# A change to a kernel

A Trainium2 kernel in Tile. Each change is traced through the code before it is run; then its result is given, and at the end why.

## The inputs

From the reference program:

~~~python
kernel_name = 'mk_gnn_ffn_d1_gnn_r8_b6500b'
def setup_inputs(seed: int=0):
    np.random.seed(seed)
    _w = jnp.asarray
    def _rec_inputs():
        import jax
        import jax.numpy as jnp
        _gk = jax.random.key(seed)
        x = -0.0002928 + 1 * jax.random.normal(jax.random.fold_in(_gk, 1), (2048, 256), jnp.float32)
        _s = jax.random.randint(jax.random.fold_in(_gk, 2), (32768,), 0, 2048, jnp.int32)
        _d = jax.random.randint(jax.random.fold_in(_gk, 3), (32768,), 0, 2048, jnp.int32)
        _loop = jnp.arange(2048, dtype=jnp.int32)
        src = jnp.concatenate([_s, _d, _loop])
        dst = jnp.concatenate([_d, _s, _loop])
        _o = jnp.argsort(dst, stable=True)
        src = src[_o]
        dst = dst[_o]
        edge_weight = 0.000469736 + 0.999927 * jax.random.normal(jax.random.fold_in(_gk, 12), (67584,), jnp.float32)
        node_vec1 = jax.random.uniform(jax.random.fold_in(_gk, 13), (2048, 1), jnp.float32, 0.0, 1)
        return (x, src, dst, edge_weight, node_vec1)
    x, src, dst, edge_weight, node_vec1 = _rec_inputs()
    def _L0_gnn_setup():
        import jax, jax.numpy as jnp
        import numpy as np
        IN_FEATURES = 2048
        OUT_FEATURES = 2048
        NNZ = 125000
        BATCH = 256
        key = jax.random.key(seed)
        k1, k2, k3 = jax.random.split(key, 3)
        x = jax.random.normal(k1, (IN_FEATURES, BATCH), dtype=jnp.float32)
        values = jax.random.normal(k2, (NNZ,), dtype=jnp.float32)
        indices = jax.random.randint(k3, (2, NNZ), 0, OUT_FEATURES, dtype=jnp.int64)
        bias = jnp.zeros((OUT_FEATURES, 1), dtype=jnp.float32)
        return {'x': x, 'values': values, 'indices': indices, 'bias': bias}
    _L0_gnn_all = _L0_gnn_setup()
    _L0_gnn_in = {k: v for k, v in _L0_gnn_all.items() if k in ()}
    del _L0_gnn_all
    def _L0_ffn_setup():
        import jax, jax.numpy as jnp
        import numpy as np
        TOP_K = 2
        LN_EPS = 1e-05
        key = jax.random.key(seed)
        ks = jax.random.split(key, 8)
        B, S, D, E, H = (16, 1024, 256, 8, 1024)
        x = jax.random.normal(ks[0], (B, S, D), dtype=jnp.float32)
        Wr = jax.random.normal(ks[1], (D, E), dtype=jnp.float32) * 0.1
        br = jnp.zeros((E,), dtype=jnp.float32)
        ln_g = jnp.ones((E, D), dtype=jnp.float32)
        ln_b = jnp.zeros((E, D), dtype=jnp.float32)
        W1 = jax.random.normal(ks[2], (E, D, H), dtype=jnp.float32) * (1.0 / np.sqrt(D))
        b1 = jnp.zeros((E, H), dtype=jnp.float32)
        W2 = jax.random.normal(ks[3], (E, H, D), dtype=jnp.float32) * (1.0 / np.sqrt(H))
        b2 = jnp.zeros((E, D), dtype=jnp.float32)
        return {'x': x, 'Wr': Wr, 'br': br, 'ln_g': ln_g, 'ln_b': ln_b, 'W1': W1, 'b1': b1, 'W2': W2, 'b2': b2}
    _L0_ffn_all = _L0_ffn_setup()
    _L0_ffn_in = {k: v for k, v in _L0_ffn_all.items() if k in ('Wr', 'br', 'ln_g', 'ln_b', 'W1', 'b1', 'W2', 'b2')}
    del _L0_ffn_all
    return {'x': x, 'src': src, 'dst': dst, 'edge_weight': edge_weight, 'node_vec1': node_vec1, 'L0_ffn_Wr': _L0_ffn_in['Wr'], 'L0_ffn_br': _L0_ffn_in['br'], 'L0_ffn_ln_g': _L0_ffn_in['ln_g'], 'L0_ffn_ln_b': _L0_ffn_in['ln_b'], 'L0_ffn_W1': _L0_ffn_in['W1'], 'L0_ffn_b1': _L0_ffn_in['b1'], 'L0_ffn_W2': _L0_ffn_in['W2'], 'L0_ffn_b2': _L0_ffn_in['b2']}
~~~

## The kernel

This version passes the check below. Parts that the changes do not touch are left out, as marked.

~~~python
from contextlib import ExitStack
import concourse.bass as bass
import concourse.tile as tile
from concourse import mybir
from concourse._compat import with_exitstack
from concourse.bass import ds
from concourse.masks import make_identity
F32 = mybir.dt.float32
BF16 = mybir.dt.bfloat16
F16 = mybir.dt.float16
I32 = mybir.dt.int32
AF = mybir.ActivationFunctionType
OP = mybir.AluOpType
AX = mybir.AxisListType
PSUM = bass.MemoryType.PSUM
DRAM = bass.MemoryType.DRAM
WAITS = mybir.DependencyInfo(mybir.DependencyClass.Sync, mybir.DependencyReason.DATA)
P = 128
EPS = 1e-5
@with_exitstack
def kernel_body(
    ctx: ExitStack,
    tc: tile.TileContext,
    x: bass.AP,
    src: bass.AP,
    dst: bass.AP,
    edge_weight: bass.AP,
    node_vec1: bass.AP,
    Wr: bass.AP,
    br: bass.AP,
    ln_g: bass.AP,
    ln_b: bass.AP,
    W1: bass.AP,
    b1: bass.AP,
    W2: bass.AP,
    b2: bass.AP,
    out: bass.AP,
):
    nc = tc.nc
    N, D = x.shape
    NE, _, H = W1.shape
    E = src.shape[0]
    NB = N // P
    EJ = E // P
    KD = D // P
    KH = H // P
    GC = 2
    NG = N // GC
    GQ = NG // P
    KW = P // GC
    LO = 64
# ... lines 52 to 59 stand in the diff
    NF = (2 * N // P + NE - 1) // TT
    NU = NF + NE
    DX = D + NE
    RW = D + 4
    AHEAD = 2
    EARLY = 3
    consts = ctx.enter_context(tc.tile_pool(name="consts", bufs=1))
    small = ctx.enter_context(tc.tile_pool(name="small", bufs=2))
# ... lines 68 to 98 stand in the diff
    nc.gpsimd.iota(jp, pattern=[[1, P]], base=0, channel_multiplier=-1)
    before = consts.tile([P, P], BF16, name="before")
    nc.vector.tensor_scalar(before, jp, 0.0, None, op0=OP.is_gt)
    ones = consts.tile([P, P], F32, name="ones")
# ... lines 103 to 113 stand in the diff
    nc.gpsimd.iota(tok1, pattern=[[P, NB], [0, 4]], base=1, channel_multiplier=1,
                   allow_small_or_imprecise_dtypes=True)
    spare_r = consts.tile([P, TT], F32, name="spare_r")
    nc.gpsimd.iota(spare_r, pattern=[[P, TT]], base=N, channel_multiplier=1,
                   allow_small_or_imprecise_dtypes=True)
    seen = consts.tile([P, NE], F32, name="seen")
    nc.gpsimd.iota(seen, pattern=[[NB, NE]], base=0, channel_multiplier=0,
                   allow_small_or_imprecise_dtypes=True)
    lists = consts.tile([P, P], F32, name="lists")
    slot_e = consts.tile([P, NU], F32, name="slot_e")
    tile_0 = consts.tile([P, TT, NU], F32, name="tile_0")
    slot_i = consts.tile([1, NU + 2], I32, name="slot_i")
# ... lines 126 to 131 stand in the diff
    iota_b = consts.tile([P, P], BF16, name="iota_b")
    nc.vector.tensor_copy(iota_b, iota_p)
    iota_h = consts.tile([P, P], F16, name="iota_h")
    nc.vector.tensor_copy(iota_h, iota_p)
    iota_1 = consts.tile([P, HI], BF16, name="iota_1")
# ... lines 137 to 172 stand in the diff
    n_d = find.tile([P, GQ, GC], F32, name="n_d")
    half = find.tile([P, GQ, GC], F32, name="half")
# ... lines 175 to 192 stand in the diff
            out=runs[q],
            out_offset=None,
            in_=one_d(dst),
            in_offset=bass.IndirectOffsetOnAxis(ap=base_i[:, q:q + 1], axis=0),
# ... lines 197 to 221 stand in the diff
        nc.vector.tensor_scalar(half[:, q, :], n_d[:, q, :], 0.5, None, op0=OP.mult)
# ... lines 223 to 228 stand in the diff
            nc.vector.bn_aggr(mv[:, b, :], bn[:, b, :])
    prep = pool("prep", 2)
    keys = pool("keys", 3)
# ... lines 232 to 240 stand in the diff
    parts = {}
    def keys_of(q):
        s_i, _ = wins[q]
        away = prep.tile([P, GC, KW], F32, name="away")
        for j in range(GC):
            nc.scalar.activation(away[:, j, :], mid_k, AF.Abs, bias=centre[:, q, j:j + 1],
                                 scale=1.0)
        h_i = prep.tile([P, P], I32, name="h_i")
        nc.vector.tensor_scalar(h_i, s_i, 6, None, op0=OP.arith_shift_right)
        h_1 = prep.tile([P, P], F32, name="h_1")
        nc.scalar.activation(h_1, h_i, AF.Identity, bias=1.0, scale=1.0)
        f = prep.tile([P, 2, P], F32, name="f")
        nc.vector.scalar_tensor_tensor(f[:, 0, :], h_i, -float(LO), s_i, op0=OP.mult, op1=OP.add)
        for j in range(GC):
            nc.vector.scalar_tensor_tensor(f[:, 1, j * KW:(j + 1) * KW], away[:, j, :],
                                           half[:, q, j:j + 1], h_1[:, j * KW:(j + 1) * KW],
                                           op0=OP.is_lt, op1=OP.mult)
        return f
    def turn_keys(q, f):
        pk = ps_k.tile([P, 3, P], F32, name="pk")
# ... lines 261 to 315 stand in the diff
            nc.tensor.matmul(pa[:, :DX], acs[c].rearrange("p h l -> p (h l)")[:, b * P:(b + 1) * P],
                             xn_sb[:, c, :], start=(c == group_of[g][0]),
                             stop=(c == group_of[g][-1]))
# ... lines 319 to 357 stand in the diff
            for b in range(2):
                for k in range(KD):
                    nc.tensor.transpose(pt[:, KD * b + k, :],
                                        acc[:, b0 + b, k * P:(k + 1) * P], ident)
            xTs[b0] = rowsp.tile([P, 2 * KD, P], F32, name="xT", bufs=4)
            nc.scalar.copy(xTs[b0], pt)
        def weigh_x(b0):
            pl = ps_s.tile([P, 512], F32, name="py1")
            for b in range(4):
                for k in range(KD):
                    nc.tensor.matmul(pl[:, b * NE:(b + 1) * NE],
                                     xTs[b0 + b // 2 * 2][:, KD * (b % 2) + k, :],
                                     wc[:, k, :], start=(k == 0), stop=(k == KD - 1))
            nc.scalar.copy(acc[:, b0:b0 + 4, D:],
                           pl[:, :4 * NE].rearrange("p (b e) -> p b e", e=NE))
        def turn_columns():
            tr = ps_k.tile([P, 3, P], F32, name="pk").rearrange("p a b -> p (a b)")
            nt = NE * KH + 2 * NE * KD + NB
            cols = consts.tile([P, nt], F32, name="cols")
            o = 0
            for rows in (b1_rows, g_rows, be_rows, nv_rows):
                m = rows.shape[0]
                nc.tensor.transpose(tr[:, o:o + m], rows, ident[:m, :m])
                o += m
            for k in range(KD):
                nc.tensor.matmul(tr[:, nt:nt + NE], ones, wr_sb[:, k, :], start=(k == 0),
                                 stop=(k == KD - 1))
            nc.scalar.copy(cols, tr[:, :nt])
            wc = consts.tile([P, KD, NE], F32, name="wc")
            nc.vector.scalar_tensor_tensor(
                wc, tr[:, None, nt:nt + NE].to_broadcast([P, KD, NE]), -1.0 / D, wr_sb,
                op0=OP.mult, op1=OP.add)
            return cols, wc
        def spread_columns():
            by_e = consts.tile([P, NE, KH + 2 * KD], F32, name="by_e")
            o = 0
            for lo, m in ((0, KH), (KH, KD), (KH + KD, KD)):
                nc.vector.tensor_copy(by_e[:, :, lo:lo + m],
# ... lines 396 to 487 stand in the diff
                                               op1=OP.subtract)
                nc.sync.dma_start(xr_d[N:, :].rearrange("(t p) c -> p t c", p=P),
                                  none[:, None, :].to_broadcast([P, TT, RW]))
                nc.sync.dma_start(y_d[N:, :].rearrange("(t p) d -> p t d", p=P),
                                  none[:, None, :D].to_broadcast([P, TT, D]))
            if n == NH - 3:
                used = small.tile([P, 2], F32, name="used", bufs=1)
                falls = find.tile([P, EJ], BF16, name="falls")
                nc.vector.scalar_tensor_tensor(falls, rows_d[:, 1:], 1.0, rows_d[:, :EJ],
                                               op0=OP.mult, op1=OP.is_lt,
                                               accum_out=used[:, 1:2])
                nc.vector.tensor_reduce(used[:, 0:1], used_q, AX.XY, OP.add)
                nc.vector.scalar_tensor_tensor(used[:, 0:1], used[:, 1:2], -float(2 * E),
                                               used[:, 0:1], op0=OP.mult, op1=OP.add)
                used_i = small.tile([1, 1], I32, name="used_i", bufs=1)
# ... lines 503 to 508 stand in the diff
        skip_runtime_bounds_check_because="a count of edges",
    )
    xn_d = dram.tile([N, DX], F32, name="xn_d")
    with tc.If(n_used < E):
        nc.sync.dma_start(xn_d.rearrange("(b p) d -> p b d", p=P), xn_sb)
        nc.sync.dma_start(acc[:, :, :D], xv)
        for b in range(NB):
            nc.vector.tensor_scalar(acc[:, b, :D], acc[:, b, :D], nv_c[:, b:b + 1], None,
                                    op0=OP.add)
        nc.vector.tensor_tensor(acc[:, :, D:], xn_sb[:, :, D:],
                                sd[:, :, None].to_broadcast([P, NB, NE]), OP.mult)
        for c in group_of[last_g]:
            nc.vector.memset(acs[c], 0.0)
        by_tile = lambda t: t.rearrange("(t p o) -> t p o", p=P, o=1)
        with tc.tile_pool(name="any", bufs=2) as anyp, tc.tile_pool(
            name="ps_any", bufs=2, space=PSUM
        ) as ps_any:
            off = anyp.tile([P, NB], F32, name="off", bufs=1)
            nc.gpsimd.iota(off, pattern=[[-P, NB]], base=0, channel_multiplier=0,
                           allow_small_or_imprecise_dtypes=True)
            with tc.For_i(0, E // P, 1) as t:
                cells = []
                for name, a, dt in (("s_t", src, I32), ("d_t", dst, I32),
                                    ("w_t", edge_weight, F32)):
                    cell = anyp.tile([P, 1], dt, name=name)
                    nc.sync.dma_start(cell, by_tile(a)[ds(t, 1)].rearrange("t p o -> (t p) o"))
                    cells.append(cell)
                s_t, d_t, w_t = cells
                g = anyp.tile([P, DX], F32, name="g")
                nc.gpsimd.indirect_dma_start(
                    out=g,
                    out_offset=None,
                    in_=xn_d[:, :],
                    in_offset=bass.IndirectOffsetOnAxis(ap=d_t, axis=0),
                )
                s_f = anyp.tile([P, 1], F32, name="s_f")
                nc.vector.tensor_copy(s_f, s_t)
                s_b = anyp.tile([P, NB], F32, name="s_b")
                nc.vector.tensor_scalar(s_b, off, s_f, None, op0=OP.add)
                for b in range(NB):
                    hot = anyp.tile([P, P], F32, name="hot")
                    nc.vector.tensor_scalar(hot, iota_p, s_b[:, b:b + 1], w_t, op0=OP.is_equal,
                                            op1=OP.mult)
                    ps = ps_any.tile([P, DX], F32, name="ps")
                    nc.tensor.matmul(ps, hot, g, start=True, stop=True)
                    nc.vector.tensor_add(acc[:, b, :], acc[:, b, :], ps)
    right = lambda name, bufs, **k: ctx.enter_context(
        tc.tile_pool(name=name, bufs=bufs, side="right", reuse_waits="tile", **k))
# ... lines 557 to 559 left out
    ps_x = ctx.enter_context(tc.tile_pool(name="ps_x", bufs=1, side="right", space=PSUM))
    ps_r = ctx.enter_context(tc.tile_pool(name="ps_r", bufs=1, side="right", space=PSUM))
    route_s = ctx.enter_context(ExitStack())
    route = route_s.enter_context(
        tc.tile_pool(name="route", bufs=2, side="right", reuse_waits="tile"))
    def new_set(pool, i, n=TT):
        return (
            pool.tile([P, n, RW], F32, name=f"xs{i}"),
            pool.tile([P, KD, H], F32, name=f"w1_{i}"),
            pool.tile([P, KH, D], F32, name=f"w2_{i}"),
            pool.tile([P, KH + 2 * KD], F32, name=f"ec{i}"),
# ... lines 571 to 594 left out
    with tc.manual_schedule(engines=ALL - {ET.Pool}):
# ... lines 596 to 599 left out
        def square(b):
            sq = route.tile([P, D], F32, name="sq")
            nc.scalar.activation(sq, acc[:, b, :D], AF.Square, bias=less_m[:, b:b + 1], scale=1.0,
                                 accum_out=squares[:, b:b + 1])
# ... lines 604 to 607 left out
        def roots(s):
            s["sd"] = sd2 = route.tile([P, 2, s["n"]], F32, name=f"sd2{s['i']}", bufs=1)
# ... lines 610 to 612 left out
        def scales(s):
            b0 = s["b"]
            s["r"] = r = route.tile([P, 2, s["n"]], F32, name=f"r{s['i']}", bufs=1)
            nc.vector.reciprocal(r, s["sd"])
            ms = route.tile([P, s["n"]], F32, name=f"ms{s['i']}", bufs=1)
            nc.vector.tensor_mul(ms, less_m[:, b0:b0 + s["n"]], r[:, 1, :])
            s["rec"] = rec = route.tile([P, s["n"], RW], F32, name=f"rec{s['i']}", bufs=1)
            for j in range(s["n"]):
                nc.scalar.activation(rec[:, j, :D], acc[:, b0 + j, :D], AF.Identity,
                                     bias=ms[:, j:j + 1], scale=r[:, 1, j:j + 1])
# ... lines 623 to 665 left out
            nc.tensor.matmul(s["all"], ones_b, s["seen_t"], start=True, stop=True)
# ... lines 667 to 746 left out
        def slots(ps):
# ... lines 748 to 754 left out
            tiles = route.tile([P, NE + 1], F32, name="tiles", bufs=1)
# ... lines 756 to 772 left out
            spans = ((0, slice(0, NF)), (1, slice(NF, NU)))
# ... lines 774 to 795 left out
        nc.gpsimd.iota(tile_0[:, :, :NF], pattern=[[1, TT], [TT, NF]], base=0,
                       channel_multiplier=0, allow_small_or_imprecise_dtypes=True)
        nc.gpsimd.iota(tile_0[:, :, NF:], pattern=[[1, TT], [1, NE]], base=0,
                       channel_multiplier=0, allow_small_or_imprecise_dtypes=True)
        over = route.tile([P, NE], F32, name="over", bufs=1)
        nc.gpsimd.iota(over, pattern=[[-N, NE]], base=P - 1, channel_multiplier=0,
                       allow_small_or_imprecise_dtypes=True)
        enough = route.tile([P, NE], F32, name="enough", bufs=1)
        nc.gpsimd.iota(enough, pattern=[[N, NE]], base=TS, channel_multiplier=0,
                       allow_small_or_imprecise_dtypes=True)
# ... lines 806 to 808 left out
        nc.gpsimd.iota(place1, pattern=[[1, TS]], base=1, channel_multiplier=0,
                       allow_small_or_imprecise_dtypes=True)
        chosen = route.tile([P, NA, TS], F32, name="chosen", bufs=1)
        def get_weights(s, e1, e2, e3, e4):
            xs, w1, w2, ec, b2r = sets[s.set]
# ... lines 814 to 817 left out
        def get_rows(s, into=None, rows=None, n=N + TS):
            for t in range(s.n):
                nc.gpsimd.indirect_dma_start(
                    out=(sets[s.set][0] if into is None else into)[:, t, :],
                    out_offset=None,
                    in_=(xr_d if rows is None else rows)[:n, :],
                    in_offset=bass.IndirectOffsetOnAxis(ap=tos[s.to][:, t:t + 1], axis=0),
# ... lines 825 to 889 left out
                py = ps_y.tile([P, D], F32, name="py")
# ... lines 891 to 932 left out
        late = [dense(last_g, b) for b in range(2)]
# ... lines 934 to 980 left out
        _, offs = nc.values_load_multi_w_load_instructions(
            slot_i[0:1, :NU], engines=[mybir.EngineType.SP], min_val=0, max_val=NE - 1,
            skip_runtime_bounds_check_because="a count of at most NE - 1 ends",
        )
# ... lines 985 to 989 left out
        more_w = ctx.enter_context(tc.tile_pool(name="more_w", bufs=1, reuse_waits="tile"))
# ... lines 991 to 998 left out
    _, (n_whole, n_half) = nc.values_load_multi_w_load_instructions(
        slot_i[0:1, NU:NU + 2], min_val=0, max_val=NF,
        skip_runtime_bounds_check_because="the sums of the experts' slots",
    )
    at = lambda ss, i: ss[i] if i < len(ss) else None
# ... lines 1004 to 1025 left out
def kernel(**inputs):
# ... lines 1027 to 1031 left out
    for name in _INS:
        a = np.ascontiguousarray(inputs[name])
        arrays[f"in_{name}"] = a
        args.append(nc.dram_tensor(f"in_{name}", a.shape, mybir.dt.from_np(a.dtype),
                                   kind="ExternalInput").ap())
    args.append(nc.dram_tensor("out_0", (2048, 256), F32, kind="ExternalOutput").ap())
# ... lines 1038 to 1041 left out
~~~

## The check

Each version is built for the chip and then run in the instruction-level simulator with its race detector on. The run must end, and the outputs must be finite and agree with the reference within bounds. A version can fail by a data race, a semaphore race, a deadlock, NaN or inf, wrong values, a read of memory that it has not written, or a refusal by the build. The simulator fills memory that was never written with NaN and refuses most reads of bytes that still belong to an earlier tile. Tile gives a tile its slot at its first write; tiles of one tag take their slots in the order in which the code first writes them, while other ready work may be reordered; a deadlock over slots is found when the kernel is built.

## Change 1, to the kernel above

~~~diff
--- before.py
+++ after.py
@@ -52,8 +52,14 @@
     HI = N // LO
     GH = P // 4
     GM = GH // 4
-    RUN = EJ + P
-    GROUPS = (1, 1, 2, 2, 2, 2, 2, 2, 2)
+    EH = EJ // 2
+    RUN = EH + P
+    STEP = E // NG
+    BACK = 4 * STEP
+    RUN_0 = 2 * BACK + P
+    LAG = 4
+    QUOTA = 8
+    GROUPS = (1, 1, 2, 4, 4, 4)
     TS = 256
     TT = TS // P
     SURE = (2 * N // P - NE) // TT
@@ -68,31 +74,64 @@
     dram = ctx.enter_context(tc.tile_pool(name="dram", bufs=1, space=DRAM))
     gnn = ctx.enter_context(ExitStack())
     xpool = gnn.enter_context(tc.tile_pool(name="xpool", bufs=1))
-    first_i = xpool.tile([P, 1], I32, name="first_i")
-    nc.sync.dma_start(first_i, dst.rearrange("(p j) -> p j", p=P)[:, 0:1])
+    CB0 = 5
+    cols_1 = gnn.enter_context(tc.tile_pool(name="cols_1", bufs=GROUPS[-1]))
+    ps_s = gnn.enter_context(tc.tile_pool(name="ps_s", bufs=5, space=PSUM))
+    edges = gnn.enter_context(ExitStack())
+    cols_0 = edges.enter_context(tc.tile_pool(name="cols_0", bufs=CB0))
+    pool = lambda name, bufs, **k: edges.enter_context(tc.tile_pool(name=name, bufs=bufs, **k))
+    find = pool("find", 1)
+    eps_sb = consts.tile([P, 1], F32, name="eps_sb")
+    nc.vector.memset(eps_sb, EPS)
+    warm_s = small.tile([P, 1], F32, name="warm_s", bufs=1)
+    nc.scalar.activation(warm_s, eps_sb, AF.Sqrt)
+    run_0 = find.tile([P, RUN_0], I32, name="run_0")
+    nf = BACK // STEP
+    part = lambda a, o, s, m, n: bass.AP(tensor=a.tensor, offset=a.offset + o, ap=[[s, m], [1, n]])
+    nc.sync.dma_start(run_0[nf:, :], part(dst, 0, STEP, P - nf, RUN_0))
+    nc.sync.dma_start(run_0[:nf, :], part(dst, 0, 0, nf, RUN_0))
+    first_i = find.tile([P, 2], I32, name="first_i")
+    nc.sync.dma_start(first_i, bass.AP(tensor=dst.tensor, offset=dst.offset, ap=[[EJ, P], [EH, 2]]))
     acc = consts.tile([P, NB, DX], F32, name="acc")
     xv = x.rearrange("(b p) d -> p b d", p=P)
     xn_sb = xpool.tile([P, NB, DX], F32, name="xn_sb")
     wr_sb = consts.tile([P, KD, NE], F32, name="wr_sb")
-    nc.scalar.dma_start(wr_sb, Wr.rearrange("(k p) e -> p k e", p=P))
     nv_rows = small.tile([NB, P], F32, name="nv_rows", bufs=1)
-    nc.scalar.dma_start(nv_rows, node_vec1.rearrange("(b p) o -> b (p o)", p=P))
-    for q in range(4):
+    b1_rows = small.tile([NE * KH, P], F32, name="b1_rows", bufs=1)
+    g_rows = small.tile([NE * KD, P], F32, name="g_rows", bufs=1)
+    be_rows = small.tile([NE * KD, P], F32, name="be_rows", bufs=1)
+    br_sb = consts.tile([P, NE], F32, name="br_sb")
+    rows_d = find.tile([P, EJ + 1], I32, name="rows_d")
+    def get_x(eng, q):
         s = slice(q * NB // 4, (q + 1) * NB // 4)
-        (nc.sync, nc.scalar)[q % 2].dma_start(acc[:, s, :D], xv[:, s, :])
-    b1_rows = small.tile([NE * KH, P], F32, name="b1_rows", bufs=1)
+        eng.dma_start(acc[:, s, :D], xv[:, s, :])
+    get_x(nc.sync, 0)
+    get_x(nc.scalar, 1)
+    nc.sync.dma_start(wr_sb, Wr.rearrange("(k p) e -> p k e", p=P))
     nc.sync.dma_start(b1_rows, b1.rearrange("e (c p) -> (e c) p", p=P))
-    g_rows = small.tile([NE * KD, P], F32, name="g_rows", bufs=1)
     nc.sync.dma_start(g_rows, ln_g.rearrange("e (k p) -> (e k) p", p=P))
-    be_rows = small.tile([NE * KD, P], F32, name="be_rows", bufs=1)
     nc.sync.dma_start(be_rows, ln_b.rearrange("e (k p) -> (e k) p", p=P))
-    br_sb = consts.tile([P, NE], F32, name="br_sb")
-    nc.scalar.dma_start(br_sb, bass.AP(tensor=br.tensor, offset=br.offset, ap=[[0, P], [1, NE]]))
-    rows_d = xpool.tile([P, EJ + 1], I32, name="rows_d")
-    nc.vector.memset(rows_d[:, EJ:], N)
-    flat = lambda n: bass.AP(tensor=dst.tensor, offset=dst.offset, ap=[[EJ, P - 1], [1, n]])
-    nc.sync.dma_start(rows_d[:P - 1, :], flat(EJ + 1))
+    nc.sync.dma_start(nv_rows, node_vec1.rearrange("(b p) o -> b (p o)", p=P))
+    get_x(nc.sync, 2)
+    get_x(nc.sync, 3)
+    nc.sync.dma_start(br_sb, bass.AP(tensor=br.tensor, offset=br.offset, ap=[[0, P], [1, NE]]))
+    nc.sync.dma_start(rows_d[:P - 1, :], part(dst, 0, EJ, P - 1, EJ + 1))
     nc.sync.dma_start(rows_d[P - 1:, :EJ], dst.rearrange("(p j) -> p j", p=P)[P - 1:, :])
+    col0 = consts.tile([P, GQ], F32, name="col0")
+    nc.gpsimd.iota(col0, pattern=[[GC * P, GQ]], base=0, channel_multiplier=GC,
+                   allow_small_or_imprecise_dtypes=True)
+    iota_p = consts.tile([P, P], F32, name="iota_p")
+    nc.gpsimd.iota(iota_p, pattern=[[1, P]], base=0, channel_multiplier=0,
+                   allow_small_or_imprecise_dtypes=True)
+    base = consts.tile([P, GQ], F32, name="base")
+    nc.gpsimd.iota(base[:, 0:1], pattern=[[0, 1]], base=-BACK, channel_multiplier=STEP,
+                   allow_small_or_imprecise_dtypes=True)
+    edge = consts.tile([P, GQ, 3], F32, name="edge")
+    nc.vector.tensor_tensor(edge, col0[:, :, None].to_broadcast([P, GQ, 3]),
+                            iota_p[:, None, :3].to_broadcast([P, GQ, 3]), OP.add)
+    nc.vector.tensor_scalar(edge, edge, -0.5, None, op0=OP.add)
+    mid = consts.tile([P, GQ], F32, name="mid")
+    nc.vector.tensor_scalar(mid[:, 0:1], base[:, 0:1], 0.0, RUN_0 / 2, op0=OP.max, op1=OP.add)
     ident = consts.tile([P, P], F32, name="ident")
     make_identity(nc, ident)
     jp = consts.tile([P, P], I32, name="jp")
@@ -103,11 +142,6 @@
     nc.vector.memset(ones, 1.0)
     ones_b = consts.tile([P, P], BF16, name="ones_b")
     nc.vector.memset(ones_b, 1.0)
-    iota_p = consts.tile([P, P], F32, name="iota_p")
-    nc.gpsimd.iota(iota_p, pattern=[[1, P]], base=0, channel_multiplier=0,
-                   allow_small_or_imprecise_dtypes=True)
-    eps_sb = consts.tile([P, 1], F32, name="eps_sb")
-    nc.vector.memset(eps_sb, EPS)
     eps2_sb = consts.tile([P, 1], F32, name="eps2_sb")
     nc.vector.memset(eps2_sb, EPS * EPS)
     tok1 = consts.tile([P, NB, 4], F16, name="tok1")
@@ -126,6 +160,7 @@
     xr_d = dram.tile([N + TS, RW], F32, name="xr_d")
     y_d = dram.tile([N + TS, D], F32, name="y_d")
     cols_d = dram.tile([NE, P, KH + 2 * KD], F32, name="cols_d")
+    nc.vector.memset(rows_d[:, EJ:], N)
     none = consts.tile([P, RW], F32, name="none")
     nc.vector.memset(none, 0.0)
     nc.vector.memset(none[:, D:D + 2], -1.0)
@@ -137,36 +172,12 @@
     nc.vector.tensor_scalar(iota_1, iota_p[:, :HI], 1.0, None, op0=OP.add)
     mid_k = consts.tile([P, KW], F32, name="mid_k")
     nc.vector.tensor_scalar(mid_k, iota_p[:, :KW], 0.5, None, op0=OP.add)
-    firsts = consts.tile([P, P], F32, name="firsts")
-    nc.gpsimd.iota(firsts, pattern=[[P, 2], [GH // 2, 2], [GH, 4], [GC, GM]], base=0,
-                   channel_multiplier=0, allow_small_or_imprecise_dtypes=True)
-    col_q = consts.tile([P, GQ], F32, name="col_q")
-    nc.gpsimd.iota(col_q, pattern=[[GC * P, GQ]], base=0, channel_multiplier=0,
-                   allow_small_or_imprecise_dtypes=True)
-    own_p = consts.tile([P, P], F32, name="own_p")
-    col_p = consts.tile([P, 1], F32, name="col_p")
-    nc.vector.scalar_tensor_tensor(own_p, firsts, 1.0, ident, op0=OP.mult, op1=OP.mult,
-                                   accum_out=col_p)
-    col0 = consts.tile([P, GQ], F32, name="col0")
-    nc.vector.tensor_scalar(col0, col_q, col_p, None, op0=OP.add)
-    edge = consts.tile([P, GQ, 3], F32, name="edge")
-    nc.vector.tensor_tensor(edge, col0[:, :, None].to_broadcast([P, GQ, 3]),
-                            iota_p[:, None, :3].to_broadcast([P, GQ, 3]), OP.add)
-    nc.vector.tensor_scalar(edge, edge, -0.5, None, op0=OP.add)
-    cols_1 = gnn.enter_context(tc.tile_pool(name="cols_1", bufs=GROUPS[-1]))
-    ps_s = gnn.enter_context(tc.tile_pool(name="ps_s", bufs=3, space=PSUM))
-    edges = gnn.enter_context(ExitStack())
-    cols_0 = edges.enter_context(tc.tile_pool(name="cols_0", bufs=6))
-    pool = lambda name, bufs, **k: edges.enter_context(tc.tile_pool(name=name, bufs=bufs, **k))
-    find = pool("find", 1)
     one_d = lambda t: t.rearrange("(e o) -> e o", o=1)
-    wins = [None] * GQ
-    runs = [None] * GQ
+    wins = {}
+    runs = [run_0] + [None] * (GQ - 1)
     used_q = find.tile([P, GQ, GC], F32, name="used_q")
     less = find.tile([P, GQ], F32, name="less")
-    base = find.tile([P, GQ], F32, name="base")
     base_i = find.tile([P, GQ], I32, name="base_i")
-    mid = find.tile([P, GQ], F32, name="mid")
     signs = find.tile([P, GQ, 3], F32, name="signs")
     at = find.tile([P, GQ, 3], F32, name="at")
     at_i = find.tile([P, GQ, GC], I32, name="at_i")
@@ -175,18 +186,16 @@
     off = find.tile([P, GQ, GC], F32, name="off")
     centre = find.tile([P, GQ, GC], F32, name="centre")
     def find_run(pf, q):
-        junk = find.tile([P, P], F32, name="less_1")
+        junk = find.tile([P, GC, P], F32, name="less_1")
         nc.vector.tensor_scalar(junk, pf, col0[:, q:q + 1], None, op0=OP.is_lt, op1=OP.add,
                                 accum_out=less[:, q:q + 1])
-    def get_runs(q0, q1, q2):
-        r = slice(q0, q1)
+    def place_runs():
+        r = slice(1, GQ)
         nc.vector.tensor_scalar(base[:, r], less[:, r], -1.0, 0.0, op0=OP.add, op1=OP.max)
-        nc.vector.tensor_scalar(base[:, r], base[:, r], float(EJ), float(E - RUN), op0=OP.mult,
+        nc.vector.tensor_scalar(base[:, r], base[:, r], float(EH), float(E - RUN), op0=OP.mult,
                                 op1=OP.min)
         nc.vector.tensor_copy(base_i[:, r], base[:, r])
         nc.vector.tensor_scalar(mid[:, r], base[:, r], RUN / 2, None, op0=OP.add)
-        for q in range(q0, q2):
-            get_run(q)
     def get_run(q):
         runs[q] = find.tile([P, RUN], I32, name="run", bufs=3)
         nc.gpsimd.indirect_dma_start(
@@ -197,25 +206,29 @@
         )
     def count_before(q, ends=range(3)):
         for i in ends:
-            sign = find.tile([P, RUN], BF16, name="sign")
-            nc.scalar.activation(sign, runs[q], AF.Sign, bias=edge[:, q, i:i + 1], scale=-1.0,
+            sign = find.tile([P, RUN_0], BF16, name="sign")
+            nc.scalar.activation(sign[:, :runs[q].shape[1]], runs[q], AF.Sign,
+                                 bias=edge[:, q, i:i + 1], scale=-1.0,
                                  accum_out=signs[:, q, i:i + 1])
-    def get_win(q):
-        nc.vector.scalar_tensor_tensor(at[:, q, :], signs[:, q, :], 0.5,
-                                       mid[:, q:q + 1].to_broadcast([P, 3]), op0=OP.mult,
+    def locate(q, i, j):
+        nc.vector.scalar_tensor_tensor(at[:, q, i:j], signs[:, q, i:j], 0.5,
+                                       mid[:, q:q + 1].to_broadcast([P, j - i]), op0=OP.mult,
                                        op1=OP.add)
-        nc.vector.tensor_scalar(at_i[:, q, :], at[:, q, :GC], float(E - KW), None, op0=OP.min)
-        wins[q] = []
-        for name, t, dt in (("s", src, I32), ("w", edge_weight, F32)):
-            w = find.tile([P, P], dt, name=f"win_{name}", bufs=3)
-            for j in range(GC):
-                nc.gpsimd.indirect_dma_start(
-                    out=w[:, j * KW:(j + 1) * KW],
-                    out_offset=None,
-                    in_=one_d(t),
-                    in_offset=bass.IndirectOffsetOnAxis(ap=at_i[:, q, j:j + 1], axis=0),
-                )
-            wins[q].append(w)
+        k = min(j, GC)
+        if i < k:
+            nc.vector.tensor_scalar(at_i[:, q, i:k], at[:, q, i:k], float(E - KW), None,
+                                    op0=OP.min)
+    def get_half(q, k, j):
+        name, t, dt = (("s", src, I32), ("w", edge_weight, F32))[k]
+        if j == 0:
+            wins.setdefault(q, []).append(find.tile([P, P], dt, name=f"win_{name}", bufs=3))
+        nc.gpsimd.indirect_dma_start(
+            out=wins[q][k][:, j * KW:(j + 1) * KW],
+            out_offset=None,
+            in_=one_d(t),
+            in_offset=bass.IndirectOffsetOnAxis(ap=at_i[:, q, j:j + 1], axis=0),
+        )
+    def spans(q):
         nc.vector.tensor_scalar(off[:, q, :], at[:, q, :GC], -float(E - KW), 0.0, op0=OP.add,
                                 op1=OP.max)
         nc.vector.tensor_tensor(n_d[:, q, :], at[:, q, 1:], at[:, q, :GC], OP.subtract)
@@ -223,6 +236,12 @@
         nc.vector.scalar_tensor_tensor(centre[:, q, :], n_d[:, q, :], -0.5, off[:, q, :],
                                        op0=OP.mult, op1=OP.subtract)
         nc.vector.tensor_scalar(used_q[:, q, :], n_d[:, q, :], float(KW), None, op0=OP.min)
+    def get_win(q):
+        locate(q, 0, 3)
+        for k in range(2):
+            for j in range(GC):
+                get_half(q, k, j)
+        spans(q)
     def block_stats(bn, mv, t, blocks):
         for b in blocks:
             nc.vector.bn_stats(bn[:, b, :], t[:, b, :D])
@@ -232,9 +251,8 @@
     hotl = pool("hotl", 2)
     hotr = pool("hotr", 2)
     rowsp = pool("rowsp", 2)
-    sums = pool("sums", 3)
     ps_k = pool("ps_k", 1, space=PSUM)
-    ps_a = pool("ps_a", 2, space=PSUM)
+    ps_a = pool("ps_a", 1, space=PSUM)
     two = lambda t, g, n: t[:, g * GH:(g + 1) * GH, None, :].to_broadcast([P, GH, n // 2, 2])
     pair = lambda t, n: t[:, None, :n].rearrange("p o (n t) -> p o n t", t=2) \
                                       .to_broadcast([P, GH, n // 2, 2])
@@ -261,55 +279,54 @@
         for i in range(2):
             nc.tensor.transpose(pk[:, i, :], f[:, i, :], ident)
         nc.tensor.transpose(pk[:, 2, :], wins[q][1], ident)
-        w2 = keys.tile([P, P, 3, 2], BF16, name="w2")
-        nc.scalar.copy(w2[:, :, 0, :], pk[:, 2, :, None].to_broadcast([P, P, 2]))
         k2 = keys.tile([P, 2, P, 2], BF16, name="k2")
         for i in range(2):
             nc.scalar.copy(k2[:, i], pk[:, i, :, None].to_broadcast([P, P, 2]))
-        parts[q] = (k2, w2, pk[:, 2, :])
-    def next_part(q, i):
-        k2, w2, rest = parts[q]
-        r = prep.tile([P, P], F32, name=f"r{i}")
-        nc.vector.tensor_tensor(r, rest, w2[:, :, i - 1, 0], OP.subtract)
-        nc.scalar.copy(w2[:, :, i, :], r[:, :, None].to_broadcast([P, P, 2]))
-        parts[q] = (k2, w2, r)
+        w_t = keys.tile([P, P], F32, name="w_t")
+        nc.scalar.copy(w_t, pk[:, 2, :])
+        parts[q] = (k2, w_t)
     def make_hots(n):
-        k2, w2, _ = parts[n // 4]
+        k2, w_t = parts[n // 4]
         g = n % 4
-        hl = hotl.tile([P, GH, LO], BF16, name="hl")
-        nc.vector.tensor_tensor(hl.rearrange("p g (n t) -> p g n t", t=2),
+        hb = hotl.tile([P, GH, LO], BF16, name="hb")
+        nc.vector.tensor_tensor(hb.rearrange("p g (n t) -> p g n t", t=2),
                                 two(k2[:, 0], g, LO), pair(iota_b, LO), OP.is_equal)
+        hl = hotl.tile([P, GH, LO], F32, name="hl")
+        casts.append(lambda: nc.scalar.copy(hl, hb))
         eq = hotr.tile([P, GH, HI], BF16, name="eq")
         nc.vector.tensor_tensor(eq.rearrange("p g (n t) -> p g n t", t=2),
                                 two(k2[:, 1], g, HI), pair(iota_1, HI), OP.is_equal)
-        hr = hotr.tile([P, GH, 3, HI], BF16, name="hr")
-        w = w2[:, g * GH:(g + 1) * GH].rearrange("p g i t -> p (g i) t")
-        nc.vector.tensor_tensor(
-            hr.rearrange("p g i (n t) -> p (g i) n t", t=2),
-            eq[:, :, None, :].to_broadcast([P, GH, 3, HI]),
-            w[:, :, None, :].to_broadcast([P, GH * 3, HI // 2, 2]), OP.mult)
+        hr = hotr.tile([P, GH, HI], F32, name="hr")
+        nc.vector.tensor_tensor(hr, eq, w_t[:, g * GH:(g + 1) * GH, None]
+                                .to_broadcast([P, GH, HI]), OP.mult)
         return hl, hr
-    def make_cols(n, hl, hr):
+    def make_cols(n, i, hl, hr):
+        if i == 0:
+            halves_of[n] = (ps_a.tile([P, GC, GM * LO], F32, name="pa"),
+                            rowsp.tile([P, GM, GC, LO], F32, name="ar"))
+        pa, ar = halves_of[n]
+        ms = range(i * GM // 2, (i + 1) * GM // 2)
+        for m in ms:
+            for c in range(4):
+                for j in range(GC):
+                    k = slice(j * KW, (j + 1) * KW)
+                    nc.tensor.matmul(pa[c * HI:(c + 1) * HI, j, m * LO:(m + 1) * LO],
+                                     hr[k, c * GM + m, :], hl[k, c * GM + m, :],
+                                     start=True, stop=True, tile_position=(j * KW, c * HI))
+        ms = slice(ms.start, ms.stop)
+        nc.scalar.copy(ar[:, ms].rearrange("p m j l -> p j m l"),
+                       pa.rearrange("p j (m l) -> p j m l", l=LO)[:, :, ms])
+    def move_cols(n):
         cb, h = n // 2, n % 2
+        ar = halves_of.pop(n)[1]
+        ad = dram.tile([P, GM * GC, LO], F32, name="ad", bufs=4)
+        nc.sync.dma_start(ad, ar.rearrange("p m j l -> p (m j) l"))
         if h == 0:
-            ars[cb] = rowsp.tile([P, HI, LO], F32, name="ar")
-        pa = ps_a.tile([P, GC, GM * LO], F32, name="pa")
-        for m in range(GM):
-            for i in range(3):
-                for c in range(4):
-                    for j in range(GC):
-                        k = slice(j * KW, (j + 1) * KW)
-                        nc.tensor.matmul(pa[c * HI:(c + 1) * HI, j, m * LO:(m + 1) * LO],
-                                         hr[k, c * GM + m, i, :], hl[k, c * GM + m, :],
-                                         start=(i == 0), stop=(i == 2),
-                                         tile_position=(j * KW, c * HI))
-        nc.scalar.copy(
-            ars[cb][:, h * HI // 2:(h + 1) * HI // 2, :].rearrange("p (m j) l -> p j m l", j=GC),
-            pa.rearrange("p j (m l) -> p j m l", l=LO))
-    def turn_cols(cb):
-        acs[cb] = (cols_1 if cb >= NB - GROUPS[-1] else cols_0).tile([P, HI, LO], F32, name="ac")
-        nc.vector.transpose(acs[cb].rearrange("p h l -> p l h"),
-                            ars[cb].rearrange("p d l -> p l d"))
+            acs[cb] = (cols_1 if cb >= NB - GROUPS[-1] else cols_0).tile([P, HI, LO], F32, name="ac")
+        for c in range(4):
+            d = h * P // 2 + c * GM * GC
+            nc.sync.dma_start(acs[cb][d:d + GM * GC],
+                              ad[c * HI:(c + 1) * HI].rearrange("h k l -> k h l"))
     def dense(g, b):
         pa = ps_s.tile([P, 512], F32, name="py1")
         for c in group_of[g]:
@@ -319,39 +336,14 @@
         return b, pa
     def add(b, pa):
         nc.vector.tensor_add(acc[:, b, :], acc[:, b, :], pa[:, :DX])
-    def add_later(b, pa):
-        k = b % 4
-        if k == 0:
-            sums_of[0] = sums.tile([P, 4, DX], F32, name="sum")
-        nc.scalar.copy(sums_of[0][:, k, :], pa[:, :DX])
-        if k == 3:
-            nc.gpsimd.dma_start(acc[:, b - 3:b + 1, :], sums_of[0], accum_op=OP.add)
     group_of = []
     for n in GROUPS:
         c0 = sum(GROUPS[:len(group_of)])
         group_of.append(range(c0, c0 + n))
-    sums_of, ars = {}, {}
-    acs = {}
+    acs, halves_of, casts = {}, {}, []
     ET = mybir.EngineType
     ALL = {ET.DVE, ET.Pool, ET.PE, ET.Activation, ET.SP}
     with tc.manual_schedule(engines=ALL):
-        nc.scalar.activation(small.tile([P, 1], F32, name="warm_s", bufs=1), eps_sb, AF.Sqrt)
-        first = find.tile([P, 1], F32, name="first")
-        nc.vector.tensor_copy(first, first_i)
-        diag = find.tile([P, P], F32, name="diag")
-        nc.vector.tensor_scalar(diag, ident, first, None, op0=OP.mult)
-        pf = ps_s.tile([P, 512], F32, name="py1")[:, :P]
-        nc.tensor.matmul(pf, ones, diag, start=True, stop=True)
-        find_run(pf, 0)
-        get_runs(0, 1, 1)
-        for q in range(1, GQ):
-            find_run(pf, q)
-        get_runs(1, GQ, 2)
-        bn = small.tile([P, NB, 6], F32, name="bn", bufs=1)
-        mv = small.tile([P, NB, 2], F32, name="mv", bufs=1)
-        block_stats(bn, mv, acc, range(0, 4))
-        count_before(0)
-        get_win(0)
         xTs = {}
         def turn_x(b0):
             pt = ps_s.tile([P, 512], F32, name="py1").rearrange("p (b r) -> p b r", r=P)
@@ -396,92 +388,109 @@
                                       cols[:, o:o + NE * m].rearrange("p (e n) -> p e n", n=m))
                 o += NE * m
             nc.sync.dma_start(cols_d.rearrange("e p c -> p e c"), by_e)
+        bn = small.tile([P, NB, 6], F32, name="bn", bufs=1)
+        mv = small.tile([P, NB, 2], F32, name="mv", bufs=1)
+        sd = small.tile([P, NB], F32, name="sd", bufs=1)
+        rs = small.tile([P, NB], F32, name="rs", bufs=1)
+        shift = small.tile([P, NB], F32, name="shift", bufs=1)
+        def scale_x(b0, n):
+            r = slice(b0, b0 + n)
+            nc.scalar.activation(sd[:, r], mv[:, r, 1], AF.Sqrt, bias=eps_sb, scale=1.0)
+            nc.vector.reciprocal(rs[:, r], sd[:, r])
+            nc.vector.scalar_tensor_tensor(shift[:, r], mv[:, r, 0], -1.0, rs[:, r], op0=OP.mult,
+                                           op1=OP.mult)
+            for b in range(b0, b0 + n):
+                nc.scalar.activation(xn_sb[:, b, :D], acc[:, b, :D], AF.Identity,
+                                     bias=shift[:, b:b + 1], scale=rs[:, b:b + 1])
+                nc.gpsimd.tensor_scalar(acc[:, b, :D], acc[:, b, :D], nv_c[:, b:b + 1], None,
+                                        op0=OP.add)
+        def weighed_x(b0, n):
+            r = slice(b0, b0 + n)
+            nc.vector.tensor_tensor(xn_sb[:, r, D:], acc[:, r, D:],
+                                    rs[:, r, None].to_broadcast([P, n, NE]), OP.mult)
+        count_before(0, (0,))
+        locate(0, 0, 1)
+        get_half(0, 0, 0)
+        first = find.tile([P, GC], F32, name="first")
+        nc.vector.tensor_copy(first, first_i)
+        diag = find.tile([P, GC, P], F32, name="diag")
+        for j in range(GC):
+            nc.vector.tensor_scalar(diag[:, j, :], ident, first[:, j:j + 1], None, op0=OP.mult)
+        pf = ps_s.tile([P, 512], F32, name="py1")[:, :GC * P].rearrange("p (j n) -> p j n", n=P)
+        nc.tensor.matmul(pf, ones, diag, start=True, stop=True)
+        find_run(pf, 1)
+        count_before(0, (1,))
+        locate(0, 1, 2)
+        get_half(0, 0, 1)
+        get_half(0, 1, 0)
+        get_half(0, 1, 1)
+        count_before(0, (2,))
+        locate(0, 2, 3)
+        spans(0)
+        for q in range(2, GQ):
+            find_run(pf, q)
+        place_runs()
+        get_run(1)
+        get_run(2)
+        cols, wc = turn_columns()
+        nv_c = cols[:, NE * (KH + 2 * KD):]
+        block_stats(bn, mv, acc, range(0, 2))
         turn_x(0)
         turn_x(2)
-        block_stats(bn, mv, acc, range(4, NB))
-        sd = small.tile([P, NB], F32, name="sd", bufs=1)
-        nc.scalar.activation(sd, mv[:, :, 1], AF.Sqrt, bias=eps_sb, scale=1.0)
-        f0 = keys_of(0)
-        turn_keys(0, f0)
-        count_before(1)
-        next_part(0, 1)
-        next_part(0, 2)
-        get_win(1)
-        get_run(2)
-        get_run(3)
-        cols, wc = turn_columns()
-        nv_c = cols[:, NE * (KH + 2 * KD):]
-        rs = small.tile([P, NB], F32, name="rs", bufs=1)
-        nc.vector.reciprocal(rs, sd)
-        shift = small.tile([P, NB], F32, name="shift", bufs=1)
-        nc.vector.scalar_tensor_tensor(shift, mv[:, :, 0], -1.0, rs, op0=OP.mult, op1=OP.mult)
-        def scale_x(b):
-            nc.scalar.activation(xn_sb[:, b, :D], acc[:, b, :D], AF.Identity,
-                                 bias=shift[:, b:b + 1], scale=rs[:, b:b + 1])
-            nc.vector.tensor_scalar(acc[:, b, :D], acc[:, b, :D], nv_c[:, b:b + 1], None,
-                                    op0=OP.add)
+        turn_keys(0, keys_of(0))
+        block_stats(bn, mv, acc, range(2, 4))
         hots = {0: make_hots(0)}
+        casts.pop()()
         NH = 2 * NB
         jobs, ready, last_g = [], 0, len(GROUPS) - 1
+        late = []
+        def more_dense(n):
+            credit[0] += QUOTA / 2
+            while jobs and (credit[0] > 0 or n >= NH):
+                g, b = jobs.pop(0)
+                credit[0] -= len(group_of[g])
+                late.append(dense(g, b))
+                if n >= NH and len(late) > 2:
+                    add(*late.pop(0))
+            if not jobs:
+                credit[0] = 0.0
+        credit = [0.0]
         for n in range(NH + 1):
-            q = n // 4
+            while late:
+                add(*late.pop(0))
+            if n < NH:
+                make_cols(n, 0, *hots[n])
             if n + 1 < NH:
                 hots[n + 1] = make_hots(n + 1)
-            f = None
-            if n == 0:
-                f = keys_of(1)
-            if n % 4 == 0 and q + 1 < GQ and n:
-                if q + 2 < GQ:
-                    count_before(q + 2)
-                next_part(q + 1, 1)
-            elif n % 4 == 1 and q + 1 < GQ:
-                if n == 1:
-                    count_before(q + 2)
-                    next_part(q + 1, 1)
-                if q + 2 < GQ:
-                    get_win(q + 2)
-                    if q + 4 < GQ:
-                        get_run(q + 4)
-                next_part(q + 1, 2)
-            elif n % 4 == 3 and q + 2 < GQ:
-                f = keys_of(q + 2)
-            if n % 2 == 0 and n:
-                turn_cols(n // 2 - 1)
-            if n < NH:
-                make_cols(n, *hots.pop(n))
-            while ready < last_g and 2 * group_of[ready][-1] + 3 <= n:
+                casts.pop()()
+            while ready < last_g and 2 * group_of[ready][-1] + LAG <= n:
                 jobs += [(ready, b) for b in range(NB)]
                 ready += 1
-            done = 0
-            while jobs and (done < 8 or n == NH):
-                done += len(group_of[jobs[0][0]])
-                add_later(*dense(*jobs.pop(0)))
-            if f is not None:
-                turn_keys(1 if n == 0 else q + 2, f)
-            if n == 0:
-                for b in range(4, 8, 2):
-                    turn_x(b)
-                for b in range(4):
-                    scale_x(b)
-                weigh_x(0)
-                weigh_x(4)
-            if n == 1:
-                for b in range(8, 12, 2):
-                    turn_x(b)
-                for b in range(4, 8):
-                    scale_x(b)
-                weigh_x(8)
-            if n == 2:
-                for b in range(12, 16, 2):
-                    turn_x(b)
-                for b in range(8, 12):
-                    scale_x(b)
-                weigh_x(12)
-                for b in range(12, 16):
-                    scale_x(b)
-                nc.vector.tensor_tensor(xn_sb[:, :, D:], acc[:, :, D:],
-                                        rs[:, :, None].to_broadcast([P, NB, NE]), OP.mult)
-            if n == 3:
+            more_dense(n)
+            if n < NH:
+                make_cols(n, 1, *hots.pop(n))
+                move_cols(n)
+            while late:
+                add(*late.pop(0))
+            for s in range(1, GQ):
+                if n == max(4 * s - 6, 0):
+                    count_before(s)
+                if n == max(4 * s - 5, 0):
+                    get_win(s)
+                    if s + 2 < GQ:
+                        get_run(s + 2)
+                if n == 4 * s - 2:
+                    turn_keys(s, keys_of(s))
+            if n < 4:
+                if n:
+                    turn_x(4 * n)
+                    turn_x(4 * n + 2)
+                    block_stats(bn, mv, acc, range(4 * n, 4 * n + 4))
+                scale_x(4 * n, 4)
+                weigh_x(4 * n)
+                weighed_x(4 * n, 4)
+            more_dense(n)
+            if n == 4:
                 spread_columns()
                 less_m = small.tile([P, NB], F32, name="less_m", bufs=1)
                 nc.vector.scalar_tensor_tensor(less_m, mv[:, :, 0], -1.0, nv_c, op0=OP.mult,
@@ -503,6 +512,8 @@
                 pu = ps_k.tile([P, 3, P], F32, name="pk")[:, 0, :1]
                 nc.tensor.matmul(pu, ones, used[:, 0:1], start=True, stop=True)
                 nc.vector.tensor_scalar(used_i, pu[0:1, :], 0.0, None, op0=OP.max)
+        while late:
+            add(*late.pop(0))
     edges.close()
     _, (n_used,) = nc.values_load_multi_w_load_instructions(
         used_i, min_val=0, max_val=E,
~~~

### Trace

1. Hunks in order.
   - Constants: EH, RUN, STEP, BACK, RUN_0, LAG, QUOTA. `GROUPS` becomes `(1, 1, 2, 4, 4, 4)`.
   - Setup: `cols_0` gets `bufs=CB0`, which is 5 (it was 6). `ps_s` goes 3 to 5. New `run_0`, and `first_i` becomes [P, 2]. Loads are reordered and `rows_d` moves to `find`.
   - `col0`, `base`, `edge`, `mid` are built earlier, and the permuted `firsts` is removed.
   - Search: `find_run` over 256 samples, `place_runs`, `locate`, `get_half`, `spans`, `get_win`.
   - Pools: `sums` removed, `ps_a` 2 to 1.
   - Hots: fp32 `hl` and `hr`, bf16 `hb`. `next_part` removed.
   - Columns: `make_cols` in halves, and `move_cols` through DRAM `ad` instead of a Vector transpose.
   - Loop: `add_later` removed, `more_dense` with a credit added, and x statistics spread over n = 0..3.

2. Numbers: N=2048, NB=16, E=67584, EJ=528, EH=264, RUN=392, NG=1024, GQ=8, STEP=66, BACK=264, RUN_0=656, HI=32, GH=32, GM=8, KW=64, NH=32.

3. Does `run_0` agree with `mid`? Partitions p>=4 load dst from 66(p-4), which equals `base` = -264+66p. Partitions 0..3 load from 0, and `mid` takes `max(base, 0)` plus 328. The sign sum is 2*less-656, so half of it plus `mid` gives base+less. The last read ends at 123*66+656=8774, inside dst. Both DMAs together fill all 128 partitions.

4. Is `at_i` written before the split gathers? `locate(0, 0, 1)` writes at_i column 0 before `get_half(0, 0, 0)`, and `locate(0, 1, 2)` writes column 1 before `get_half(0, 0, 1)`. `locate(0, 2, 3)` has k=2, writes only `at`, and then `spans(0)` reads all three. Each half is written before `keys_of(0)`.

5. Does `find_run` have its operands? `pf` is [P, 2, 128], 256 fp32 columns in one bank. `diag` is filled for both j. `junk` has the same shape. `less` columns 1..7 are filled before `place_runs` reads `1:GQ`; column 0 is not read.

6. PSUM: `ps_s` 5 banks, `ps_k` 1536 bytes is 1 bank, and `pa` is 2*512*4=4096 bytes, so 2 banks. The sum is 8, which is the partition's bank count as the Trainium skill's PSUM page gives it.

7. The fp32 matmuls in `make_cols` each start and stop alone. j=0 and j=1 are different row tiles, and the PSUM page warns about row tiles writing one bank. Here `pa[:, j]` is 512 fp32, exactly one bank per j, so the two row tiles keep apart.

8. `nc.gpsimd.tensor_scalar` in `scale_x` touches `acc` and `nv_c`, both SBUF, so the PSUM ban does not bite. The raw `acc` block is read by `turn_x` and `block_stats` before this write: blocks 0..3 before the loop, later ones just ahead of `scale_x(4 * n, 4)`.

9. `ps_s` slots: how many `late` tiles live at once? Each call adds 4 credits, and groups of size 1 give at most 4 tiles. They are drained before the next `turn_x` or call. At n=32, more than two causes an immediate `add`. Five slots hold.

10. `cols_0` slots: can `acs` of every block get one? `move_cols(n)` with n=2*cb makes `acs[cb]` and its first write is the SP DMA from `ad`. The slot is free only after the last `dense` of the group holding the old block. Groups are {0}, {1}, {2,3}, {4..7}, {8..11}, {12..15}; blocks 12..15 use `cols_1`, so blocks 0..11 share 5 slots.
    - Group 0 is ready at n = 0+4 = 4: 16 jobs of cost 1 at 8 per n, finished at the end of n=5.
    - Group 1 is ready at 6 and done at the end of n=7.
    - Group 2 is ready at 2*3+4=10: cost 32, done at the end of n=13.
    - Group 3 is ready at 2*7+4=18: each call has 4 credits and each job costs 4, so one job per call, two per n. Sixteen jobs run n=18..25.

11. Slot occupancy by hand. n=8: blocks 2,3,4. n=10: 2..5. n=12: 2..6, exactly 5. n=14: 2 and 3 are free after n=13, so 4..7. n=16: 4..8, exactly 5. n=18: block 9 asks for a sixth slot. Before `move_cols(18)` only one job of group 3, (3, 0), has been issued. Every job of the group reads `acs[4]` to `acs[7]`, and (3, 15) is issued at the end of n=25. `acs[8]` belongs to group 4, ready only at n=26. No slot is free at n=18.

12. Could the blocked write simply wait while PE runs on to n=25? The block is in `tc.manual_schedule(engines=ALL)`, and SP is in `ALL`. The `acs[9]` DMAs precede on SP the `nc.sync.dma_start(ad, ...)` of n=19.
    - That DMA is the reader that frees `ar` of n=19. `ar` is in `rowsp`, bufs=2.
    - `ar` of n=20 takes the slot of n=18, whose `ad` copy was ahead of the stuck DMA. `ar` of n=21 needs the slot of n=19, or that of n=20, whose reader is also behind the stuck DMA.
    - So the ScalarE copy of `pa` for n=21 waits. `pa` has one buffer, so the matmuls of n=22 wait. The dense jobs of n=22..25 stand behind them on PE.
    - The SP write waits for those jobs, which wait for SP: a cycle.

13. Does the scheduler escape by giving block 9 its slot later? The order of SP is the written one, and even a deferred `acs[9]` write needs SP to pass it. The old version emptied groups of two with six slots: at n=18 it had no group of four to retain. With the new `GROUPS` the need is six and `CB0 = 5` supplies five, so the count does not depend on timing.

14. The remaining copy: `ad[c*HI:(c+1)*HI]` is [32, 16, 64], turned to [16, 32, 64], and goes to partitions d..d+15 of `acs`, with d = h*64+c*16. Both halves cover 128 partitions, matching column order 2p+j from `col0`. `ad` adds no second cycle.

15. Weighing: the searched positions, PSUM banks and the DRAM transposition hold on the printed lines. The fault is the slot count in `cols_0` at n=18, certain on every schedule and met at build time, ahead of any value. The forecast is a deadlock over slots.

Verdict before the run: it deadlocks (chance of passing: 5 in 100).

### Result

The version deadlocked.

~~~text
DeadlockException: Deadlock detected!
Tile ac_2447 (needed by I-2448, InstDMACopy from kernel.py::328) is waiting for a slot of tag 'ac' (without tag= or offset=, a tile's tag is its name) of pool 'cols_0' (bufs=5); all of that tag's slots are held by ac_1451, ac_1622, ac_1870, ac_2061, ac_2277.
Tile ar_2696 (needed by I-2729, InstTensorCopy from kernel.py::317) is waiting for a slot of tag 'ar' (without tag= or offset=, a tile's tag is its name) of pool 'rowsp' (bufs=2); all of that tag's slots are held by ar_2486, ar_2601.
If the tiles on a line above must be live at the same time, raise bufs= for their tag or give some of them another tag.
  line 1049, in kernel: with tile.TileContext(nc) as tc:
~~~

## Trying a fix

Steps 11 and 12 found it: the five holders of `cols_0` are blocks 4 to 8, `ac_2447` is block 9, and `ar_2696` is the `rowsp` side. Step 13's six falls short: group {4..7} lasts until n=25, so blocks 4..11 need eight. Pairs before the last group need five.

~~~diff
--- before.py
+++ after.py
@@ -60,5 +60,5 @@
     LAG = 4
     QUOTA = 8
-    GROUPS = (1, 1, 2, 4, 4, 4)
+    GROUPS = (1, 1, 2, 2, 2, 2, 2, 4)
     TS = 256
     TT = TS // P
~~~

A pair's 16 jobs cost 32 and take four n: {4,5} runs n=14..17, {6,7} 18..21, {8,9} 22..25, {10,11} 26..29. Live blocks peak at five, at n=12, 16 and 20. The last group keeps four and `cols_1` its size, so no SBUF is added, where eight slots would cost 24 KiB. At most two `late` tiles of a pair live per call. The main risk is a value or space fault that the deadlock hid. Chance of passing: 77 in 100.

The patched version passed the check.

The run confirms that pairs before the last group fit the five `cols_0` slots, and no fault that the deadlock hid appeared in this check; the patched version was not run on a chip. The patch cures the fault. It keeps the last group of four and gives up the two earlier ones: blocks 4..11 go in pairs, two more groups and 32 more `dense` jobs, each with its `add`.

## Why change 1 failed

The deciding rule is in the code and the message: a first write whose tag has no free slot waits for a release, and SP keeps the written order, so it cannot pass that blocked write to reach the copies on which the releasing `dense` jobs depend. Before the change, groups of one or two with six slots in `cols_0` kept the count low, and `turn_cols` wrote `acs` on VectorE, so no SP copy stood between `ar` and `acs`.

On a chip. The build stops while the instructions are being ordered, so no program exists and nothing reaches a chip.

The trace in hindsight. Step 11 decided it, with step 12 giving the cycle; both agree with the message. Step 13 is false in "the need is six": blocks 4..7 stay until n = 25, while blocks 8, 9, 10 and 11 are written at n = 16, 18, 20 and 22. Six slots alone would stop at n = 20 (not run). The message settles the `cols_0` count and the `ar` link. The patched version passed the check with the lines of steps 3 to 8 and 14 unchanged. Step 9's count of at most four `late` tiles holds for it too, as a pair has two per call.

To carry over. When a change enlarges the groups whose tiles are released together, or delays their consumers, count live tiles at each first write up to the last release, and compare the peak with `bufs`. Then follow the in-order queue behind the blocked write to see whether the releasing work depends on it.
